# A change to a kernel

A Trainium2 kernel in raw Bass. Each change is traced through the code before it is run; then its result is given, and at the end why.

## The inputs

From the reference program:

~~~python
kernel_name = 'mk_flamingo_gated_d2_seqx_r8_696e46'
~~~

The reference program's inputs, by name, type and shape:

~~~text
x: float32 [4, 256, 256]
ctx_1024: float32 [4, 256, 128]
g_xattn: float32 [2]
g_ffn: float32 [2]
L0_xattn_Wq: float32 [128, 128]
L0_xattn_bq: float32 [128]
L0_xattn_Wk: float32 [128, 128]
L0_xattn_bk: float32 [128]
L0_ffn_w_gate_up: float32 [2048, 256]
L0_ffn_w_proj: float32 [256, 1024]
L1_xattn_in_proj_w: float32 [256, 128]
L1_xattn_conv_w: float32 [256, 4]
L1_xattn_conv_b: float32 [256]
L1_xattn_x_proj_w: float32 [40, 256]
L1_xattn_dt_proj_w: float32 [256, 8]
L1_xattn_dt_proj_b: float32 [256]
L1_xattn_A_log: float32 [256, 16]
L1_xattn_D: float32 [256]
L1_ffn_router_weight: float32 [256, 64]
L1_ffn_gate_proj: float32 [64, 256, 96]
L1_ffn_up_proj: float32 [64, 256, 96]
L1_ffn_down_proj: float32 [64, 96, 256]
~~~

## The kernel

This version passes the check below. Parts that the changes do not touch are left out, as marked.

~~~python
from contextlib import ExitStack
import numpy as np
import concourse.bass as bass
from concourse import mybir
ALU = mybir.AluOpType
ACT = mybir.ActivationFunctionType
AX = mybir.AxisListType
F32 = mybir.dt.float32
BF16 = mybir.dt.bfloat16
F16 = mybir.dt.float16
F32R = mybir.dt.float32r
I16 = mybir.dt.int16
I32 = mybir.dt.int32
P = 128
B, L, D, C = 4, 256, 256, 128
TOK = B * L
NT = TOK // P
# ... lines 18 to 22 left out
E, I, TOPK, CAP = 64, 96, 8, 128
HI, LO = 16, 8
assert CAP == P == HI * LO
GE = 8
GROUPS = ((0, 2), (2, E // GE))
FIRST = GROUPS[0][1] * GE
AT_ONCE = 1
RING = 16
PRE = 16
NX = 8
ROUNDS = E // NX
TAKEN = -3.0e38
LN_EPS = 1e-5
RMS_EPS = float(np.finfo(np.float32).eps)
# ... lines 37 to 42 stand in the diff
B_ROW = 32
PHASES = 4
STEPS = PHASES * DS
UNITS = STEPS // 4
ON_DVE = tuple(f for f in range(UNITS) if f % 4)
PAIRS = STEPS // 2
def part(ap, *dims, offset=0):
    return bass.AP(tensor=ap.tensor, offset=ap.offset + offset, ap=[list(ap.ap[0])] + [list(d) for d in dims])
def load_of_C(q):
    return q % (DS // 2) + (DS // 2) * (q // DS)
def silus_before(f):
    return sum(1 if g in ON_DVE else 2 for g in range(f))
class Semaphores:
    def __init__(self, sem):
# ... lines 57 to 81 left out
        self.cb_out = sem("cb_out")
# ... lines 83 to 110 left out
        self.m_ye = sem("m_ye")
# ... lines 112 to 156 left out
        self.ss_ps = sem("ss_ps")
        self.wpT_sb = sem("wpT_sb")
        self.y2_sb = sem("y2_sb")
        self.x3_ps = sem("x3_ps")
        self.x3_sb = sem("x3_sb")
        self.lg_ps = sem("lg_ps")
        self.pos_ps = sem("pos_ps")
        self.oh_ok = sem("oh_ok")
        self.tab_ps = sem("tab_ps")
        self.diag_ok = sem("diag_ok")
        self.idx_ps = sem("idx_ps")
        self.idx_step = sem("idx_step")
        self.m_xT_ps = sem("m_xT_ps")
# ... lines 170 to 175 stand in the diff
        self.coef_ok = sem("coef_ok")
        self.x2_sb = sem("x2_sb")
        self.r_top = sem("r_top")
        self.r_rep = sem("r_rep")
        self.r_slot = sem("r_slot")
        self.cb_sum = sem("cb_sum")
def build(nc, x, ctx_in, g_xattn, g_ffn, Wq, bq, Wk, bk, w_gate_up, w_proj, in_proj_w, conv_w, conv_b,
          x_proj_w, dt_proj_w, dt_proj_b, A_log, D_skip, router_w, gate_proj, up_proj, down_proj, out):
    with ExitStack() as stack:
        def sb(name, shape, dt=F32):
            return stack.enter_context(nc.sbuf_tensor(name, shape, dt))
        def sem(name):
            return stack.enter_context(nc.semaphore(name))
        bank = [stack.enter_context(nc.psum_tensor(f"bank{i}", [P, 512], F32)) for i in range(8)]
        bc_rows = nc.dram_tensor("bc_rows", [2 * DS, TOK], F32, kind="Internal").ap()
        routed = nc.dram_tensor("routed", [TOK, XW], F32, kind="Internal").ap()
        sums = nc.dram_tensor("sums", [NACC * AROWS, D], F32, kind="Internal").ap()
        x_res = sb("x_res", [P, NT, D])
# ... lines 194 to 204 left out
        tg = sb("tg", [P, 4])
# ... lines 206 to 228 left out
        wpT = sb("wpT", [P, HC, D])
# ... lines 230 to 236 left out
        ARENA = RING * (2 * 2 * I + D)
# ... lines 238 to 241 left out
        NQ = 16 * D + 2 * H
# ... lines 243 to 250 left out
        q_cols = (slice(0, 16 * D), slice(16 * D, NQ))
# ... lines 252 to 255 left out
        q_groups = (slice(0, 16 * D // GROUP), slice(16 * D // GROUP, NG))
# ... lines 257 to 268 left out
        ident = sb("ident", [P, P])
# ... lines 270 to 287 left out
        zero_f = sb("zero_f", [P, D])
# ... lines 289 to 291 left out
        d0, u0, s0 = delta[:, 0, 0:1], du[:, 0, 0:1], xs[:, 0, 0, :].bitcast(F32)
# ... lines 293 to 302 left out
        diag = part(s0, (GE * LO, GE), (GE, LO), (1, GE), offset=NT * E)
        rd = sb("rd", [P, GE, LO])
        lexp = part(s0, (1, GE * P // 2), offset=2 * NT * E).bitcast(F16).rearrange("p (g h l) -> p g h l", g=GE, h=HI)
        row1 = sb("row1", [P, E])
        fix = sb("fix", [P, E])
        row_i = sb("row_i", [P, E], I32)
        tok_i = sb("tok_i", [P, E], I32)
        xe = part(ssm_flat, (XW, NX), (1, XW))
        xeT = part(ssm_flat, (D, 2), (1, D), offset=2560)
        sg = part(ssm_flat, (P, 2), (1, I), offset=3072)
        hh = part(ssm_flat, (P, 2), (1, I), offset=3584)
        hhT = part(ssm_flat, (P, 2), (1, P), offset=4096)
        ye = part(ssm_flat, (D, NX), (1, D), offset=4608)
# ... lines 316 to 321 stand in the diff
        def of_gate():
            return bank[1][:, 0:I]
        def of_up():
            return bank[1][:, I:2 * I]
        def of_hidden():
            return bank[2][0:I, 0:P]
        def of_result():
            return bank[3][:, 0:D]
        def y_of(c, h):
            return bank[((0, 3), (6, 7))[c][h]][:, :]
        def x3_of(j):
            return bank[(5, 4, 0, 3)[j // 2]][:, (j % 2) * D:(j % 2) * D + D]
        tiles = "p a (b d) -> p (a b) d"
        acc_rows = [v.rearrange(tiles, d=D) for v in (delta[:, :, :], du[:, :, :], u[:, :, :], Bbc)]
        res = xnT[:, :, :].rearrange(tiles, d=D)
# ... lines 337 to 344 left out
        m_scatter = {k: sem(f"m_scatter{k}") for k in range(NX) if k not in ON_PE}
        ld_comb = [sem(f"ld_comb{k}") for k in range(4 * NACC)]
        block = stack.enter_context(nc.Block())
        halves = range(2)
        xn = [xw[:, j, 0:D] for j in range(NT)]
        def of_step(k):
            phase, n = k // DS, k % DS
            th, h = phase // 2, phase % 2
            return th, h, n, slice(th * 512, th * 512 + 512)
        @block.sync
        def _(sp):
            sp.dma_start(ctx_sb[:, :, :], ctx_in.rearrange("b (h p) c -> p (b h) c", p=P)).then_inc(s.ld_ctx, 16)
            sp.dma_start(w_small[:, :, :], in_proj_w.rearrange("(h p) d -> p h d", p=P)).then_inc(s.ld_inproj, 16)
            sp.dma_start(x_res[:, :, :], x.rearrange("b (h p) d -> p (b h) d", p=P)).then_inc(s.ld_x, 16)
            sp.dma_start(wq_sb[:, 0, :], Wq).then_inc(s.ld_wqk, 16)
            sp.dma_start(wq_sb[:, 1, :], Wk).then_inc(s.ld_wqk, 16)
            sp.dma_start(q_raw[:, 0:16 * D].rearrange("p (c d) -> p c d", d=D),
                         w_gate_up.rearrange("(c p) d -> p c d", p=P)).then_inc(s.ld_quant, 16)
            sp.dma_start(q_raw[:, 16 * D:NQ].rearrange("p (c d) -> p c d", d=H),
# ... lines 364 to 366 left out
            sp.dma_start(sums.rearrange("(p r) d -> p r d", p=P),
                         part(zero_f[:, :], (0, NACC * AROWS // P), (1, D))).then_inc(s.zfill, 16)
# ... lines 369 to 413 left out
            for c in range(2):
                t = slice(4 * c, 4 * c + 4)
                rows = routed.rearrange("(p j) n -> p j n", p=P)[:, t]
                sp.wait_ge(s.xn_sb, 2 * NT + 4 * c + 4)
                sp.dma_start(rows[:, :, 0:D], xw[:, t, 0:D]).then_inc(s.ld_routed, 16)
                sp.wait_ge(s.r_w, 2 * c + 2)
                sp.dma_start(rows[:, :, D:XW], xw[:, t, D:XW]).then_inc(s.ld_routed, 16)
            for k in range(2):
                sp.wait_ge(ld_moe[k], 48 * PRE // 4)
            sp.sem_inc(s.moe_ready, PRE // 2 - 1)
            with sp.Fori(PRE // 4, E // 4) as i:
                for b in range(2):
                    sp.wait_ge(s.m_y_ps, i * 4 + (2 * b + 2 - RING))
                    moe_load(b, i * 4 + 2 * b)
                    if b == 0:
                        sp.wait_ge(ld_moe[1], i * 48)
                    else:
                        sp.wait_ge(ld_moe[0], i * 48 + 48)
                    sp.sem_inc(s.moe_ready, 1)
            sp.wait_ge(ld_moe[1], 48 * (E // 4))
            sp.sem_inc(s.moe_ready, 1)
            def sum_load(a, t, done):
# ... lines 436 to 444 stand in the diff
                sp.wait_ge(s.cb_out, q + 1)
                sp.dma_start(out[q].rearrange("(h p) d -> p h d", p=P), res[:, 2 * q:2 * q + 2, :]).then_inc(s.st_out, 16)
            sp.wait_ge(s.st_out, 16 * B)
            sp.wait_ge(s.st_bc, 32)
            sp.wait_ge(s.zfill, 16)
        @block.gpsimd
        def _(pool):
            pool.memset(ident[:, :], 0.0).then_inc(s.c_fix, 1)
            pool.memset(ones_b[:, :], 1.0).then_inc(s.c_fix, 1)
            pool.memset(ones_f[:, :], 1.0).then_inc(s.c_fix, 1)
            pool.memset(mhalf[:, :], -0.5).then_inc(s.c_fix, 1)
            pool.memset(mean_f[:, :], 1.0 / D).then_inc(s.c_fix, 1)
            pool.wait_ge(s.c_fix, 5)
            pool.affine_select(out=ident[:, :], in_=ident[:, :], compare_op=ALU.not_equal, fill=1.0, base=0,
# ... lines 459 to 462 left out
            pool.tensor_copy(ident_b[:, :], ident[:, :]).then_inc(s.c_ident, 1)
# ... lines 464 to 468 left out
            others = [k for k in range(NX) if k not in ON_PE]
            for k in range(NX):
                plane = others.index(k) % NACC if k in others else 0
                pool.iota(part(sum_base[:, 0:1], (NX, ROUNDS), offset=k), [[0, ROUNDS]],
# ... lines 473 to 478 left out
            def ln_rstd(n, chunks=(0, 1)):
                for c in chunks:
                    t = slice(4 * c, 4 * c + 4)
                    pool.wait_ge(s.ln_stats, 16 * n - 8 + 8 * c)
                    pool.tensor_single_scalar(rstd[:, t], mv[:, t, 1], LN_EPS, op=ALU.add).then_inc(s.ln_v, 1)
# ... lines 484 to 490 left out
            def rest_of_du(h, t):
                pool.wait_ge(s.delta_sb, 2)
                pool.wait_ge(s.u_sb, 2)
                pool.tensor_tensor(du[:, h, t], delta[:, h, t], u[:, h, t], ALU.mult).then_inc(s.du_sb, 1)
            def rest_low(k):
                kc, c = k % 2, slice((k // 2) * 512, (k // 2) * 512 + 512)
# ... lines 497 to 500 left out
            def product(q):
# ... lines 502 to 507 left out
                pool.tensor_tensor(prod[:, a:b, :], hs[:, a:b, :], C_all[:, 2 * (q % 8):2 * (q % 8) + 2, :], ALU.mult).then_inc(s.prod_ok, 1)
            def pool_hidden(f):
# ... lines 510 to 513 left out
                pool.tensor_tensor(hT[f % 2], gate_sb, up_sb, ALU.mult).then_inc(s.h_ok, 1)
            def add_square(f):
                pool.wait_ge(s.hsq_ok, f + 1)
                pool.wait_ge(s.acc_ok, f + 2)
                pool.tensor_tensor(acc_sq[:, f // 8, :], acc_sq[:, f // 8, :], hsq[f % 2], ALU.add).then_inc(s.acc_ok, 1)
# ... lines 519 to 521 left out
            for f in range(UNITS - 1):
# ... lines 523 to 534 left out
                if f == 1:
                    rest_of_du(1, slice(0, TOK))
                if f == 2:
                    rest_of_du(0, slice(512, TOK))
# ... lines 539 to 543 left out
            def weights(c):
                t = slice(4 * c, 4 * c + 4)
                pool.wait_ge(s.r_mask, c + 1)
                pool.wait_ge(s.r_exp, 4 * c + 4)
                pool.tensor_tensor(xw[:, t, D:XW], prob[:, t, :], mask_b[:, t, :], ALU.mult).then_inc(s.r_w, 1)
            def share(c):
                t = slice(4 * c, 4 * c + 4)
                pool.wait_ge(s.r_w, 2 * c + 1)
                pool.wait_ge(s.r_topsum, 2 * c + 2)
                pool.tensor_tensor(xw[:, t, D:XW], xw[:, t, D:XW], part(rasum[:, 4 * c:4 * c + 1], (1, 4), (0, E)), ALU.mult).then_inc(s.r_w, 1)
            ln_rstd(4, (0,))
            weights(0)
            ln_rstd(4, (1,))
            share(0)
            weights(1)
            share(1)
            pool.iota(token, [[1, NT], [NT, P]], base=0, channel_multiplier=0,
                      allow_small_or_imprecise_dtypes=True).then_inc(s.m_oh, 1)
            pool.wait_ge(s.ld_routed, 64)
            def gather(e):
                k = e % NX
# ... lines 565 to 571 stand in the diff
                if scattered.index(e) >= NACC:
                    pool.wait_ge(m_scatter[before % NX], 16 * (before // NX + 1))
                pool.wait_ge(s.m_ye, e + 2)
                pool.indirect_dma_start(out=sums, out_offset=bass.IndirectOffsetOnAxis(ap=idx2[:, k, 1:2], axis=0),
                                        in_=ye[:, k, :], in_offset=None, compute_op=ALU.add).then_inc(m_scatter[k], 16)
            for e in range(NX):
# ... lines 578 to 590 stand in the diff
            act.dma_start(xp_sb, x_proj_w).then_inc(s.ld_ssmw, 16)
            act.dma_start(dtw_sb, dt_proj_w.rearrange("(h p) r -> p h r", p=P)).then_inc(s.ld_ssmw, 16)
            act.dma_start(conv_sb[:, :, :], conv_w.rearrange("(h p) k -> p h k", p=P)).then_inc(s.ld_cols, 16)
            act.dma_start(A_sb[:, :, :], A_log.rearrange("(h p) n -> p h n", p=P)).then_inc(s.ld_cols, 16)
            for k, v in enumerate((conv_b, dt_proj_b, D_skip)):
                act.dma_start(vec_rows[2 * k:2 * k + 2, :], v.rearrange("(h p) -> h p", p=P)).then_inc(s.ld_ssmw, 16)
            for k, v in enumerate((bq, bk)):
                act.dma_start(vec_rows[6 + k:7 + k, :], v.rearrange("(a p) -> a p", a=1)).then_inc(s.ld_ssmw, 16)
            for k, v in enumerate((g_xattn, g_ffn)):
                act.dma_start(gates[:, 2 * k:2 * k + 2], bass.AP(tensor=v.tensor, offset=v.offset, ap=[[0, P], [1, 2]])).then_inc(s.ld_cols, 16)
            NCOLS = 16 * 4
            act.wait_ge(s.c_pad, 1)
            for k in range(4):
                act.wait_ge(s.xin_ps, k + 1)
                act.activation(xin[:, k // 2, 2 * (k % 2):2 * (k % 2) + 2, DC - 1:], bank[(5, 6, 7, 0)[k]][:, :].rearrange("p (b l) -> p b l", l=L),
                               ACT.Copy).then_inc(s.xin_sb, 1)
            act.wait_ge(s.wT_ps, 2)
            act.wait_ge(s.c_pad, 2)
            for dst, n, src in ((0, DR, 0), (DR, DS, DR + DS)):
                act.activation(xprojT[:, :, dst:dst + n], part(bank[2][:, 0:1], (XD, 2), (1, n), offset=DI + src), ACT.Copy)
            act.activation(xprojT[:, :, B_ROW:B_ROW + DS], part(bank[2][:, 0:1], (XD, 2), (1, DS), offset=DI + DR), ACT.Copy).then_inc(s.wT_sb, 1)
            act.wait_ge(s.wT_ps, 3)
            act.activation(dtT[:, :], bank[3][0:DR, 0:DI], ACT.Copy).then_inc(s.wT_sb, 1)
            act.activation(cols[:, :], bank[3][:, DI:DI + 8], ACT.Copy).then_inc(s.wT_sb, 1)
            act.wait_ge(s.wT_ps, 4)
            act.activation(wqkT[:, :, :], part(bank[4][:, 0:1], (C, 2), (1, C)), ACT.Copy).then_inc(s.wT_sb, 1)
            act.wait_ge(s.ld_cols, NCOLS)
            act.activation(tg[:, :], gates[:, :], ACT.Tanh).then_inc(s.tg_sb, 1)
            act.activation(A_sb[:, :, :], A_sb[:, :, :], ACT.Exp).then_inc(s.Aneg, 1)
            act.wait_ge(s.Aneg, 1)
            act.activation(A_sb[:, :, :], A_sb[:, :, :], ACT.Copy, scale=-1.0).then_inc(s.Aneg, 1)
# ... lines 622 to 629 left out
            for k in range(4):
                act.wait_ge(s.xn1T_ps, k + 1)
                act.activation(xnT[:, k % 2, (k // 2) * 512:(k // 2) * 512 + 512], bank[(5, 6, 7, 0)[k]][:, :], ACT.Copy).then_inc(s.xn1T_sb, 1)
# ... lines 633 to 639 left out
            for c in range(2):
                for j in range(4 * c, 4 * c + 4):
                    act.wait_ge(s.att_r, 1)
                    act.activation(att[:, j, :], att[:, j, :], ACT.Copy, scale=rasum[:, j:j + 1]).then_inc(s.att_n, 1)
                act.wait_ge(s.xd_ps, c + 1)
                act.activation(xdbl[:, c * 512:(c + 1) * 512], bank[5 + c][0:XR, :], ACT.Copy).then_inc(s.xd_sb, 1)
# ... lines 646 to 648 left out
            for b in range(B):
                act.wait_ge(s.attT_ps, b + 1)
                act.activation(attT[:, 2 * b:2 * b + 2, :], bank[1 + b][:, :].rearrange("p (a m) -> p a m", m=L), ACT.Copy).then_inc(s.attT_sb, 1)
            def normalised_rows(c):
                act.wait_ge(s.nmr_ok, c + 1)
                for j in range(4 * c, 4 * c + 4):
                    act.activation(xn[j], x_res[:, j, :], ACT.Identity, bias=nmr[:, j:j + 1], scale=rstd[:, j:j + 1]).then_inc(s.xn_sb, 1)
# ... lines 656 to 669 left out
            for h in halves:
                act.activation(skip_diag[:, h, :], ident[:, :], ACT.Copy, scale=cols[:, 4 + h:5 + h]).then_inc(s.skip_ok, 1)
            normalised_rows(1)
            def keep_quantised(k):
# ... lines 674 to 676 left out
                act.activation(dst, src, ACT.Copy).then_inc(s.quantT_sb, 1)
            def keep_high(k):
                kc, c = k % 2, slice((k // 2) * 512, (k // 2) * 512 + 512)
                act.wait_ge(s.xn2T_ps, k + 1)
                act.wait_ge(s.q_step, 8)
                act.activation(xs[:, 0, kc, c], bank[1 + k][:, :], ACT.Copy).then_inc(s.xs_hi, 1)
            def keep_middle(k):
                kc, c = k % 2, slice((k // 2) * 512, (k // 2) * 512 + 512)
                act.wait_ge(s.xs_rest, k + 1)
                act.activation(xs[:, 1, kc, c], xnT[:, kc, c], ACT.Copy).then_inc(s.xs_mid, 1)
            def keep_du(p):
# ... lines 688 to 690 left out
                act.activation(bank[5][:, :], du[:, p % 2, (p // 2) * 512:(p // 2) * 512 + 512], ACT.Copy).then_inc(s.du_ps, 1)
            def keep_project_weights(k):
                act.wait_ge(s.quantT_ps, 5 + k)
                act.wait_ge(s.st_bc, 32)
                act.activation(wpT[:, :, k * P:k * P + P], bank[1 + k][:, :].bitcast(BF16).rearrange("p (a m) -> p a m", m=P), ACT.Copy).then_inc(s.wpT_sb, 1)
# ... lines 696 to 709 left out
            def keep_y(p):
                act.wait_ge(s.sum_ok, DS * (p + 1))
                act.activation(y_buf[:, p % 2, (p // 2) * 512:(p // 2) * 512 + 512], bank[3][:, :], ACT.Copy).then_inc(s.y_sb, 1)
            def keep_projection():
                for k in range(2):
                    act.wait_ge(s.proj_ok, 8)
                    act.activation(xw[:, 2 * k:2 * k + 2, 0:D], bank[1 + k][:, :].rearrange("p (a m) -> p a m", m=D), ACT.Copy).then_inc(s.po_copy, 1)
# ... lines 717 to 727 left out
            for f in range(UNITS):
# ... lines 729 to 738 left out
                if f not in ON_DVE:
                    act.activation(up_sb, bank[0][:, :], ACT.Copy).then_inc(s.silu_ok, 1)
# ... lines 741 to 754 left out
            def keep_x2(c):
                for kc in range(2):
                    act.wait_ge(s.xn4T_ps, 2 * c + kc + 1)
                    act.activation(x2T[:, kc, c * 512:c * 512 + 512], bank[6 + kc][:, :], ACT.Copy).then_inc(s.xn4T_sb, 1)
            def gate_z(c):
                act.wait_ge(s.nmr_ok, c + 3)
                for j in (4 * c, 4 * c + 2, 4 * c + 1, 4 * c + 3):
                    act.activation(xnT[:, j % 2, (j // 2) * L:(j // 2) * L + L], x_res[:, j, :], ACT.Silu,
# ... lines 763 to 777 left out
            for q, k in enumerate((5, 4, 0, 3)):
                act.activation(x_res[:, 2 * q:2 * q + 2, :], bank[k][:, :].rearrange("p (j d) -> p j d", d=D), ACT.Copy).then_inc(s.x3_sb, 1)
            act.sem_inc(s.m_hT, 1)
            act.sem_inc(s.m_ye, 1)
            act.sem_inc(s.m_xT, 1)
            def take_input(k, e):
                act.wait_ge(s.m_xT_ps, e + 1)
                act.activation(xeT[:, k % 2, :], of_input(), ACT.Copy).then_inc(s.m_xT, 1)
            def act_turned(k):
                act.activation(hhT[0:I, k % 2, :], of_hidden(), ACT.Copy).then_inc(s.m_hT, 1)
            def act_result(k, n):
                act.wait_ge(s.m_y_ps, n)
                act.wait_ge(s.idx_ok, n)
                act.activation(ye[:, k, :], of_result(), ACT.Copy).then_inc(s.m_ye, 1)
# ... lines 792 to 800 left out
                        act_turned(k)
                        act_result(k, k + 1)
                    if not (first and k < AT_ONCE + 2):
                        act_result((k - 2) % NX, e - 1)
                    if not (first and k < AT_ONCE + 1):
                        act.wait_ge(s.m_hT_ps, e + 1)
                        act_turned((k - 1) % NX)
            take_input(0, 0)
            act_experts(0, first=True)
            with act.Fori(1, ROUNDS - 1) as i:
                act_experts(i)
            act_experts(ROUNDS - 1, last=True)
            act_result(NX - 2, E - 1)
# ... lines 814 to 819 stand in the diff
            pe.wait_ge(s.ld_ctx, 16)
            for j in range(NT):
                ins = pe.transpose(bank[j // 4][:, (j % 4) * P:(j % 4) * P + P], ctx_sb[:, j, :], ident[:, :])
                if j % 4 == 3:
                    ins.then_inc(s.ctxT_ps, 1)
            pe.wait_ge(s.ld_inproj, 16)
            for h in halves:
                ins = pe.transpose(bank[5][:, h * P:h * P + P], w_small[:, h, :], ident[:, :])
            ins.then_inc(s.wT_ps, 1)
            pe.wait_ge(s.ctxT_sb, 3)
            for k in range(4):
                pe.matmul(bank[(5, 6, 7, 0)[k]][:, :], inprojT[:, (k // 2) * P:(k // 2) * P + P], ctxT[:, (k % 2) * 512:(k % 2) * 512 + 512],
                          start=True, stop=True).then_inc(s.xin_ps, 1)
            pe.wait_ge(s.ld_ssmw, 16 * 7)
            for h in halves:
                ins = pe.transpose(bank[2][:, DI + h * XD:DI + h * XD + XD], xp_sb[:, h * P:h * P + P], ident[0:XD, 0:XD])
            ins.then_inc(s.wT_ps, 1)
            for h in halves:
                pe.transpose(bank[3][0:DR, h * P:h * P + P], dtw_sb[:, h, :], ident[:, :])
            ins = pe.transpose(bank[3][:, DI:DI + 8], vec_rows, ident[0:8, 0:8])
            ins.then_inc(s.wT_ps, 1)
            pe.wait_ge(s.ld_wqk, 32)
            for h in halves:
                ins = pe.transpose(bank[4][:, h * P:h * P + P], wq_sb[:, h, :], ident[:, :])
            ins.then_inc(s.wT_ps, 1)
            def transpose_tokens(n, banks, done, halves=(0, 1)):
                for c in halves:
                    for kc in range(2):
                        for j in range(4):
                            pe.wait_ge(s.xn_sb, NT * (n - 1) + 4 * c + j + 1)
                            ins = pe.transpose(bank[banks[2 * c + kc]][:, j * P:j * P + P], xw[:, 4 * c + j, kc * P:kc * P + P], ident[:, :])
# ... lines 851 to 867 left out
            for b in range(B):
                for kh in halves:
                    for qh in halves:
                        pe.wait_ge(s.att_n, 2 * b + qh + 1)
                        ins = pe.transpose(bank[1 + b][:, kh * L + qh * P:kh * L + qh * P + P], att[:, 2 * b + qh, kh * P:kh * P + P], ident[:, :])
# ... lines 873 to 888 left out
            qv = q_r[:, q_cols[0]].rearrange("p (c d) -> p c d", d=D)
# ... lines 890 to 905 left out
            def sum_state(a, first=False):
                for t in range(4):
                    ins = pe.matmul(bank[3][:, t * P:t * P + P], prod[:, a, t * P:t * P + P], ident[:, :], start=first and t == 0, stop=False,
                                    is_transpose=True, skip_group_check=True)
# ... lines 910 to 916 left out
            def sum_late(f):
# ... lines 918 to 923 left out
                if f % 4 == 1:
                    p = f // 4
                    pe.wait_ge(s.skip_ok, 2)
                    for t in range(4):
                        a = (p // 2) * 512 + t * P
                        pe.matmul(bank[3][:, t * P:t * P + P], u[:, p % 2, a:a + P], skip_diag[:, p % 2, :], start=False, stop=False, skip_group_check=True)
            def project(f):
                pe.wait_ge(s.h_ok, f + 1)
                for t in range(4):
                    ins = pe.matmul(bank[1 + t // 2][:, (t % 2) * D:(t % 2) * D + D], hT[f % 2][:, t * P:t * P + P], wpT[:, f % 8, :],
                                    start=False, stop=False, skip_group_check=True)
                ins.then_inc(s.proj_ok, 1)
            def zero(banks):
                for k in banks:
                    pe.matmul(bank[k][:, :], zeros_b[:, 0:P], zeros_b[:, :], start=True, stop=False, skip_group_check=True)
# ... lines 939 to 989 left out
            def turn_x2(c):
# ... lines 991 to 993 left out
                for kc in range(2):
                    for j in range(4 * c, 4 * c + 4):
                        pe.wait_ge(s.x2_sb, j + 1)
                        ins = pe.transpose(bank[6 + kc][:, (j % 4) * P:(j % 4) * P + P], x_res[:, j, kc * P:kc * P + P], ident[:, :])
                    ins.then_inc(s.xn4T_ps, 1)
            def own_part(c):
                pe.wait_ge(s.xn4T_sb, 2 * c + 2)
                for j in range(4 * c, 4 * c + 4):
                    if j == 6:
                        pe.wait_ge(s.y_sb, 4)
                    for kc in range(2):
                        pe.matmul(x3_of(j)[:, kc * P:kc * P + P], x2T[:, kc, j * P:j * P + P], ident[:, :], start=j % 2 == 0 and kc == 0, stop=False,
                                  is_transpose=True, skip_group_check=True)
            def logits_of_x2(c):
                pe.wait_ge(s.x2_sb, 6 + 2 * c)
                pe.wait_ge(s.xn4T_sb, 2 * c + 2)
                for j in range(4 * c, 4 * c + 4):
                    for kc in range(2):
                        pe.matmul(bank[1 + c][:, (j % 4) * E:(j % 4) * E + E], x2T[:, kc, j * P:j * P + P], router_sb[:, kc, :],
                                  start=kc == 0 and j % 4 == 0, stop=False, skip_group_check=True)
            def logits_of_y(c):
                pe.wait_ge(s.y2_sb, 2 * c + 2)
                for j in range(4 * c, 4 * c + 4):
                    for h in halves:
                        ins = pe.matmul(bank[1 + c][:, (j % 4) * E:(j % 4) * E + E], u[:, h, j * P:j * P + P], router_sb[:, h, :],
                                        start=False, stop=h == 1, skip_group_check=True)
                ins.then_inc(s.lg_ps, 1)
            def add_y(c):
                for j in range(4 * c, 4 * c + 4):
                    for h in halves:
                        ins = pe.matmul(x3_of(j)[:, h * P:h * P + P], u[:, h, j * P:j * P + P], ident[:, :], start=False, stop=h == 1, is_transpose=True, skip_group_check=True)
# ... lines 1025 to 1031 left out
            def turn_y(c):
                pe.wait_ge(s.y_sb, 4)
                pe.wait_ge(s.xn4T_sb, 4 * c)
                for h in halves:
                    for t in range(4):
                        ins = pe.transpose(y_of(c, h)[:, t * P:t * P + P], y_buf[:, h, c * 512 + t * P:c * 512 + t * P + P], ident[:, :])
# ... lines 1038 to 1068 left out
            pe.wait_ge(s.idx_step, 1)
            pe.wait_ge(s.x3_sb, 4)
            pe.sem_inc(s.m_hT_ps, 1)
            def turn_input(k, landed):
                pe.wait_ge(m_gather[k], landed)
                for t in range(2):
                    ins = pe.transpose(of_input()[:, t * P:t * P + P], part(xe[:, k, 0:1], (2, P), offset=t), ident[:, :])
                ins.then_inc(s.m_xT_ps, 1)
            def turn_hidden(k, e):
                pe.wait_ge(s.m_hh, e + 2)
                pe.transpose(of_hidden(), hh[:, k % 2, :], ident[:, :]).then_inc(s.m_hT_ps, 1)
            def down(k, slot, e, first=False):
                pe.wait_ge(s.m_hT, e + 2)
# ... lines 1082 to 1100 stand in the diff
                        pe.wait_ge(s.moe_ready, i * (NX // 2) + (k // 2 + 1))
                    e = i * NX + k
                    slot = (i * NX) % RING + k
                    pe.wait_ge(s.m_xT, e + 2)
                    if not (first and k < 1):
                        pe.wait_ge(s.m_hh, e + 1)
                    for t in range(2):
                        ins = pe.matmul(bank[1][:, 0:2 * I], xeT[:, k % 2, t * P:t * P + P], w_gu[:, :, bass.ds(slot, 1), t * I:(t + 1) * I],
                                        start=t == 0, stop=t == 1)
                    ins.then_inc(s.m_gu_ps, 1)
                    if not (last and k == NX - 1):
                        turn_input((k + 1) % NX, i * 16 + (16 if k < NX - 1 else 32))
                    if first and k < AT_ONCE:
# ... lines 1114 to 1126 left out
                        pe.wait_ge(s.idx_step, 6)
                        zero((7,))
                    if not (first and k < 6):
                        place_of_step(k, i)
                    if first and k == 6:
                        by_slot(1)
            turn_input(0, 16)
            pe_experts(0, first=True)
            with pe.Fori(1, ROUNDS - 1) as i:
                pe_experts(i)
            pe_experts(ROUNDS - 1, last=True)
            down(NX - 2, RING - 2, E - 2)
            turn_hidden(NX - 1, E - 1)
# ... lines 1140 to 1150 stand in the diff
                for j in range(4 * c, 4 * c + 4):
                    dve.wait_ge(s.ln_r, 2 * n - 1 + j // 4)
                    dve.tensor_scalar(xn[j], x_res[:, j, :], mv[:, j, 0:1], rstd[:, j:j + 1], ALU.subtract, ALU.mult).then_inc(s.xn_sb, 1)
            def statistics(n, update=None, updated=None, chunks=(0, 1)):
                for c in chunks:
                    if update:
                        for j in range(4 * c, 4 * c + 4):
                            update(j)
                    for j in range(4 * c, 4 * c + 4):
                        if update:
                            dve.wait_ge(updated, j + 1)
                        dve.bn_stats(stats[:, j, :], x_res[:, j, :]).then_inc(s.ln_stats, 1)
                    for j in range(4 * c, 4 * c + 4):
                        dve.wait_ge(s.ln_stats, 16 * (n - 1) + 4 * c + j + 1)
                        dve.bn_aggr(mv[:, j, :], stats[:, j, :]).then_inc(s.ln_stats, 1)
            def mean_over_deviation(n, c):
                t = slice(4 * c, 4 * c + 4)
                dve.wait_ge(s.ln_r, 2 * n - 1 + c)
                dve.scalar_tensor_tensor(out=nmr[:, t], in0=mv[:, t, 0], scalar=-1.0, in1=rstd[:, t], op0=ALU.mult, op1=ALU.mult).then_inc(s.nmr_ok, 1)
# ... lines 1170 to 1180 left out
            def convolve(h):
                dve.wait_ge(s.xin_sb, 2 * h + 2)
                ub = u[:, h, :].rearrange("p (b l) -> p b l", l=L)
                for k in range(DC):
                    src = xin[:, h, :, k:k + L]
                    if k == 0:
                        dve.tensor_scalar(ub, src, conv_sb[:, h, 0:1], cols[:, h:h + 1], ALU.mult, ALU.add).then_inc(s.conv, 1)
                    else:
                        dve.wait_ge(s.conv, 4 * h + k)
                        dve.scalar_tensor_tensor(out=ub, in0=src, scalar=conv_sb[:, h, k:k + 1], in1=ub, op0=ALU.mult, op1=ALU.add).then_inc(s.conv, 1)
            def scales(part2):
                g = q_groups[part2]
                dve.wait_ge(s.q_cast, part2 + 1)
                dve.tensor_reduce(q_sum[:, g], qg[:, g, :], AX.X, ALU.add).then_inc(s.q_scales, 1)
                dve.wait_ge(s.q_scales, 2 * part2 + 1)
                dve.tensor_scalar(q_scale[:, g, :], part(q_sum[:, g.start:g.start + 1], (1, g.stop - g.start), (0, 2)), 1.0 / GROUP, 1e-8, ALU.mult, ALU.max).then_inc(s.q_scales, 1)
# ... lines 1197 to 1202 left out
            def restored(part2):
                t = q_cols[part2]
                dve.wait_ge(s.q_step, 2 * part2 + 2)
                dve.tensor_tensor(q_v[:, t], q_v[:, t], q_abs[:, t], ALU.add).then_inc(s.q_step, 1)
            def quantised(part2):
# ... lines 1208 to 1210 left out
                dve.tensor_tensor(q_sign[:, t], q_sign[:, t], q_m[:, t], ALU.mult).then_inc(s.q_step, 1)
                dve.wait_ge(s.q_step, 2 * part2 + 7)
                dve.tensor_tensor(q_r[:, t], q_v[:, t], q_sign[:, t], ALU.mult).then_inc(s.q_step, 1)
# ... lines 1214 to 1227 left out
            def softplus_rest(h, meanwhile):
                dve.wait_ge(s.sp_exp, h + 1)
                dve.tensor_scalar(Bbc[:, h, :], delta[:, h, :], 1.0, None, ALU.add).then_inc(s.sp_c, 1)
                dve.wait_ge(s.sp_c, 3 * h + 1)
                dve.scalar_tensor_tensor(out=Bbc[:, h, :], in0=Bbc[:, h, :], scalar=-1.0, in1=delta[:, h, :], op0=ALU.add, op1=ALU.subtract).then_inc(s.sp_c, 1)
# ... lines 1233 to 1237 left out
            def x1(j):
                dve.wait_ge(s.xm_ps, 2 * (j // 2) + 2)
                dve.scalar_tensor_tensor(out=x_res[:, j, :], in0=bank[1 + j // 2][:, (j % 2) * L:(j % 2) * L + L], scalar=tg[:, 0:1],
                                         in1=x_res[:, j, :], op0=ALU.mult, op1=ALU.add).then_inc(s.x1_sb, 1)
# ... lines 1242 to 1245 left out
            for h in halves:
                dve.wait_ge(s.sp_c, 3 * h + 3)
                dve.wait_ge(s.sp_ln, h + 1)
                dve.tensor_tensor(delta[:, h, :], Cbc[:, h, :], Bbc[:, h, :], ALU.add).then_inc(s.delta_sb, 1)
# ... lines 1250 to 1252 left out
            for k in range(4):
                kc, c = k % 2, slice((k // 2) * 512, (k // 2) * 512 + 512)
# ... lines 1255 to 1259 left out
            dve.tensor_tensor(bank[5][:, :], delta[:, 0, 0:512], u[:, 0, 0:512], ALU.mult).then_inc(s.du_ps, 1)
            dve.wait_ge(s.quantT_sb, 2)
            def mean_squares(c, src):
                dve.wait_ge(s.ss_ps, c + 1)
                dve.tensor_scalar(ssum[:, 4 * c:4 * c + 4], src[:, 0:4], 1.0 / H, RMS_EPS, ALU.mult, ALU.add).then_inc(s.ss_sb, 1)
            def state(k):
# ... lines 1266 to 1272 left out
                dve.tensor_tensor(x[:, :], bank[5][:, :], B_buf[q % 3][:, k % 2, :], ALU.mult).then_inc(s.dBu_ok, 1)
# ... lines 1274 to 1277 left out
                dve.tensor_tensor_scan(hs[:, k % 4, :], dA[:, k % 3, :], x[:, :], 0.0, ALU.mult, ALU.add).then_inc(s.scan_ok, 1)
            def hidden(f):
# ... lines 1280 to 1283 left out
                dve.tensor_tensor(hT[f % 2], gate_sb, bank[0][:, :], ALU.mult).then_inc(s.h_ok, 1)
# ... lines 1285 to 1297 left out
            def coefficient(c, n):
# ... lines 1299 to 1303 left out
                dve.tensor_scalar(coef[:, 4 * c:4 * c + 4], rinv[:, 4 * c:4 * c + 4], tg[:, 2:3], None, ALU.mult).then_inc(s.coef_ok, 1)
                dve.wait_ge(s.coef_ok, n)
            def x2(c):
                for j in range(4 * c, 4 * c + 4):
                    dve.scalar_tensor_tensor(out=x_res[:, j, :], in0=xn[j] if c == 0 else bank[1 + j // 2 - 2][:, (j % 2) * D:(j % 2) * D + D], scalar=coef[:, j:j + 1], in1=x_res[:, j, :], op0=ALU.mult, op1=ALU.add).then_inc(s.x2_sb, 1)
# ... lines 1309 to 1315 left out
            def x2_of(j):
                return x_res[:, j, :]
# ... lines 1318 to 1320 left out
            dve.tensor_tensor(prod[:, 2:4, :], hs[:, 2:4, :], C_all[:, DS - 2:DS, :], ALU.mult).then_inc(s.last_ok, 1)
# ... lines 1322 to 1329 left out
            dve.tensor_reduce(d_e[:, :], ident[:, :].rearrange("p (a b) -> p b a", b=GE), AX.X, ALU.add).then_inc(s.diag_ok, 1)
            dve.tensor_reduce(d_hi[:, :], ident[:, :].rearrange("p (a b) -> p a b", b=GE), AX.X, ALU.add).then_inc(s.diag_ok, 1)
            dve.wait_ge(s.diag_ok, 2)
            dve.tensor_copy(d_eh[:, :], d_e[:, :]).then_inc(s.diag_ok, 1)
            def gated(c, h):
                dve.wait_ge(s.y_turned, 2 * c + h + 1)
                dve.wait_ge(s.z_sb, 4 * c + 2 * h + 2)
                c2 = slice(c * 512, c * 512 + 512)
                dve.scalar_tensor_tensor(out=u[:, h, c2], in0=y_of(c, h), scalar=tg[:, 1:2], in1=xnT[:, h, c2], op0=ALU.mult, op1=ALU.mult).then_inc(s.y2_sb, 1)
# ... lines 1339 to 1343 left out
            def select(c):
                t = slice(4 * c, 4 * c + 4)
# ... lines 1346 to 1354 left out
                dve.tensor_scalar(pos[:, t, :], rep[:, t, :], 0.5 * TAKEN, 4096.0, ALU.is_ge, ALU.mult).then_inc(s.r_slot, 1)
            def shifts(c):
                t = slice(4 * c, 4 * c + 4)
                mean_over_deviation(4, c)
                dve.scalar_tensor_tensor(out=nmax[:, t], in0=top8[:, t, 0], scalar=-1.0, in1=rstd[:, t], op0=ALU.mult, op1=ALU.mult).then_inc(s.r_sub, 1)
            def top_sum(c):
                t = slice(4 * c, 4 * c + 4)
                dve.wait_ge(s.r_w, 2 * c + 1)
                dve.tensor_reduce(asum[:, t], xw[:, t, D:XW], AX.X, ALU.add).then_inc(s.r_topsum, 1)
# ... lines 1364 to 1372 left out
            dve.tensor_tensor(pos[:, :, :], pos[:, :, :], bank[7][:, :].rearrange("p (j e) -> p j e", e=E), ALU.add).then_inc(s.r_slot, 1)
            dve.wait_ge(s.r_slot, 3)
            dve.tensor_scalar(hi_i, pos_row, 0.125, -3.5 * 0.125, ALU.mult, ALU.add).then_inc(s.r_slot, 1)
# ... lines 1376 to 1378 left out
            dve.scalar_tensor_tensor(out=lo_h, in0=hi_i, scalar=-8.0, in1=pos_row, op0=ALU.mult, op1=ALU.add).then_inc(s.r_slot, 1)
            def match_first():
# ... lines 1381 to 1389 left out
                dve.tensor_tensor(v, v, part(row_of[:, 0, 0:1], (0, LO), (E, NT), (1, FIRST)), ALU.mult).then_inc(s.oh_ok, 1)
# ... lines 1391 to 1395 left out
            def match_lo():
# ... lines 1397 to 1401 left out
                dve.tensor_tensor(v, v, part(row_of[:, 0, 0:1], (0, LO), (E, NT), (1, (g1 - g0) * GE)), ALU.mult).then_inc(s.oh_ok, 1)
            def diagonals(a, steps=(0, 1, 2)):
                g0, g1 = GROUPS[a]
                n, g = g1 - g0, slice(g0, g1)
                if 0 in steps:
                    dve.wait_ge(s.tab_ps, a + 1)
                    dve.tensor_tensor(diag[:, g], bank[6 + a][:, g0 * GE * LO:g1 * GE * LO].rearrange("p (g l e) -> p g l e", g=n, l=LO),
                                      part(d_e[:, 0:1], (0, n), (0, LO), (1, GE)), ALU.mult).then_inc(s.diag_ok, 1)
                if 1 in steps:
                    dve.wait_ge(s.diag_ok, 4 + 3 * a)
                    dve.tensor_reduce(rd[:, g, :], diag[:, g], AX.X, ALU.add).then_inc(s.diag_ok, 1)
                if 2 in steps:
                    dve.wait_ge(s.diag_ok, 5 + 3 * a)
                    dve.tensor_tensor(lexp[:, g], part(rd[:, g0, 0:1], (LO, n), (0, HI), (1, LO)),
                                      part(d_hi[:, 0:1], (0, n), (1, HI), (0, LO)), ALU.mult).then_inc(s.diag_ok, 1)
            def rows(a):
                t = slice(GROUPS[a][0] * GE, GROUPS[a][1] * GE)
                dve.wait_ge(s.idx_ps, a + 1)
                if a == 0:
                    dve.tensor_scalar(idx2[:, :, 0], bank[6][:, 0:NX], -1.0, 0.0, ALU.add, ALU.max).then_inc(s.m_idx, NX)
                dve.tensor_copy(row1[:, t], bank[6 + a][:, t]).then_inc(s.idx_step, 1)
                dve.wait_ge(s.idx_step, 5 * a + 1)
                dve.tensor_scalar(tok_i[:, t], row1[:, t], -1.0, 0.0, ALU.add, ALU.max).then_inc(s.idx_step, 1)
                dve.tensor_scalar(fix[:, t], row1[:, t], 0.0, spare_row[:, 0:1], ALU.is_equal, ALU.mult).then_inc(s.idx_step, 1)
                dve.wait_ge(s.idx_step, 5 * a + 3)
                dve.scalar_tensor_tensor(out=fix[:, t], in0=row1[:, t], scalar=-1.0, in1=fix[:, t], op0=ALU.add, op1=ALU.add).then_inc(s.idx_step, 1)
                dve.wait_ge(s.idx_step, 5 * a + 4)
                dve.tensor_tensor(row_i[:, t], fix[:, t], sum_base[:, t], ALU.add).then_inc(s.idx_step, 1)
# ... lines 1430 to 1440 left out
            def places_of(b, e):
                dve.tensor_scalar(places[:, b, :, :].rearrange("p j m -> p (j m)"), token, part(fix[:, 0:1], (1, 1), offset=e), None,
                                  ALU.is_equal).then_inc(s.m_oh, 1)
            def two_parts(b, k, count):
                y, hi, lo = ye[:, k, :], ye_parts[:, b, 0, :], ye_parts[:, b, 1, :]
                dve.tensor_copy(hi, y).then_inc(s.m_oh, 1)
                dve.wait_ge(s.m_oh, count + 2)
                dve.tensor_tensor(lo, y, hi, ALU.subtract).then_inc(s.m_oh, 1)
            def dve_experts(i, first=False, last=False):
                for k in range(NX):
# ... lines 1451 to 1454 left out
                    dve.scalar_tensor_tensor(out=hh[:, k % 2, :], in0=sg[:, k % 2, :], scalar=part(xe[:, k, 0:1], (1, 1), offset=D + e),
                                             in1=of_up(), op0=ALU.mult, op1=ALU.mult).then_inc(s.m_hh, 1)
                    if k not in ON_PE and not first:
                        dve.wait_ge(m_scatter[k], i * 16)
# ... lines 1459 to 1463 left out
                    if k % 2 == 1 and not (first and k < 5):
                        if first:
                            dve.wait_ge(s.m_oh, 1)
                        else:
                            dve.wait_ge(s.m_placed, i * 8 + (k - 7))
                        b = ((k - 5) // 2) % 2
                        places_of(b, e - PLACED_LATE)
                        dve.wait_ge(s.m_ye, e - 2)
                        two_parts(b, (k - PLACED_LATE) % NX, i * 12 + (3 * k - 15) // 2 + 1)
                    if not last:
                        dve.wait_ge(s.m_hh, i * NX + (k + 2))
                        dve.tensor_copy(idx2[:, k, 0:1], tok_i[:, bass.ds(i * NX + (k + NX), 1)]).then_inc(s.m_idx, 1)
            dve_experts(0, first=True)
# ... lines 1477 to 1500 stand in the diff
        "L1_ffn_down_proj"]
def kernel(**inputs):
    import concourse.bacc as bacc
    from concourse.bass_utils import run_bass_kernel_spmd
    nc = bacc.Bacc("TRN2", target_bir_lowering=False, num_devices=1)
    arrays, args = {}, []
    for name in _INS:
        a = np.ascontiguousarray(inputs[name])
        arrays[f"in_{name}"] = a
        args.append(nc.dram_tensor(f"in_{name}", a.shape, mybir.dt.from_np(a.dtype), kind="ExternalInput").ap())
    args.append(nc.dram_tensor("out_x", (B, L, D), F32, kind="ExternalOutput").ap())
    build(nc, *args)
    r = run_bass_kernel_spmd(nc, [arrays], core_ids=[0])
    return r.results[0]["out_x"]
~~~

## The check

Each version is built for the chip and then run in the instruction-level simulator with its race detector on. The run must end, and the outputs must be finite and agree with the reference within bounds. A version can fail by a data race, a semaphore race, a deadlock, NaN or inf, wrong values, a read of memory that it has not written, or a refusal by the build. The simulator fills memory that was never written with NaN and refuses most reads of bytes that still belong to an earlier tile.

## Change 1, to the kernel above

~~~diff
--- before.py
+++ after.py
@@ -37,6 +37,8 @@
 NACC = 2
 ON_PE = (1, 3, 5, 7)
 PLACED_LATE = 4
+PLACED_TOO = E - 2
+SETS = E // 2 + 1
 AROWS = TOK + P
 XW = D + E
 XR = 48
@@ -170,6 +172,8 @@
         self.m_hh = sem("m_hh")
         self.m_oh = sem("m_oh")
         self.m_placed = sem("m_placed")
+        self.acc_sb = sem("acc_sb")
+        self.acc_turned = sem("acc_turned")
         self.m_xT = sem("m_xT")
         self.q_step = sem("q_step")
         self.xs_mid = sem("xs_mid")
@@ -316,6 +320,7 @@
         idx2 = sb("idx2", [P, NX, 2], I32)
         token = part(xin[:, 0, 0, 0:1], (1, TOK // 2)).bitcast(F16)
         places = nc.alloc_sbuf_tensor_at("places", [P, 2, NT, P], F32R, offset=at_wgu).ap()
+        acc_T = part(s0, (1024, 2), (512, 2), (1, 512))
         ye_parts = nc.alloc_sbuf_tensor_at("ye_parts", [P, 2, 2, D], F32R, offset=at_ffn).ap()
         def of_input():
             return bank[0][:, 0:D]
@@ -436,9 +441,9 @@
                 src = sums[a * AROWS:a * AROWS + TOK, :].rearrange("(p j) d -> p j d", j=NT)
                 sp.dma_start(acc_rows[a][:, t], src[:, t]).then_inc(done, 16)
             others = [k for k in range(NX) if k not in ON_PE]
-            for a in range(NACC):
+            for a in (1, 0):
                 for k in others[a::NACC]:
-                    sp.wait_ge(m_scatter[k], 16 * ROUNDS)
+                    sp.wait_ge(m_scatter[k], 16 * (ROUNDS if k != PLACED_TOO % NX else ROUNDS - 1))
                 for q in range(4):
                     sum_load(a, slice(2 * q, 2 * q + 2), ld_comb[4 * a + q])
             for q in range(4):
@@ -565,7 +570,7 @@
                 pool.wait_ge(s.m_idx, e + 1)
                 pool.indirect_dma_start(out=xe[:, k, :], out_offset=None, in_=routed,
                                         in_offset=bass.IndirectOffsetOnAxis(ap=idx2[:, k, 0:1], axis=0)).then_inc(m_gather[k], 16)
-            scattered = [e for e in range(E) if e % NX not in ON_PE]
+            scattered = [e for e in range(E) if e % NX not in ON_PE and e != PLACED_TOO]
             def scatter(e):
                 k = e % NX
                 before = scattered[scattered.index(e) - NACC]
@@ -578,13 +583,13 @@
                 gather(e)
             pool.wait_ge(s.zfill, 16)
             for e in range(E):
-                if e % NX not in ON_PE:
+                if e in scattered:
                     scatter(e)
                 if e + NX < E:
                     gather(e + NX)
             for k in range(NX):
                 if k not in ON_PE:
-                    pool.wait_ge(m_scatter[k], 16 * ROUNDS)
+                    pool.wait_ge(m_scatter[k], 16 * (ROUNDS if k != PLACED_TOO % NX else ROUNDS - 1))
                 pool.wait_ge(m_gather[k], 16 * ROUNDS)
         @block.scalar
         def _(act):
@@ -814,6 +819,10 @@
             act.wait_ge(s.m_hT_ps, E + 1)
             act_turned(NX - 1)
             act_result(NX - 1, E)
+            for t in range(2):
+                act.wait_ge(s.m_placed, E + 1 + t)
+                for h in range(2):
+                    act.activation(acc_T[:, h, t, :], bank[4 + 2 * h + t][:, :], ACT.Copy).then_inc(s.acc_sb, 1)
         @block.tensor
         def _(pe):
             pe.wait_ge(s.c_ident, 1)
@@ -1082,19 +1091,18 @@
                 if not first:
                     pe.wait_ge(s.m_ye, e + 1)
                 pe.matmul(of_result(), hhT[0:I, k % 2, :], w_dn[:, bass.ds(slot, 1), :], start=True, stop=True).then_inc(s.m_y_ps, 1)
-            def place(b, tiles):
-                for j in tiles:
+            def place(b, channels=(0, 1), tokens=(0, 1)):
+                for h in channels:
                     for c in range(2):
-                        ins = pe.matmul(bank[4 + j // 2][:, (j % 2) * D:(j % 2) * D + D], places[:, b, j, :], ye_parts[:, b, c, :],
-                                        start=False, stop=False, skip_group_check=True)
+                        for t in tokens:
+                            ins = pe.matmul(bank[4 + 2 * h + t][:, :], ye_parts[:, b, c, h * P:h * P + P], places[:, b, 4 * t:4 * t + 4, :],
+                                            start=False, stop=False, skip_group_check=True)
                 ins.then_inc(s.m_placed, 1)
             def place_of_step(k, i):
                 b = (k // 2 + 1) % 2
                 if k % 2 == 0:
                     pe.wait_ge(s.m_oh, i * 12 + (3 * k // 2 - 5))
-                    place(b, range(4))
-                else:
-                    place(b, range(4, 8))
+                place(b, (k % 2,))
             def pe_experts(i, first=False, last=False):
                 for k in range(NX):
                     if k % 2 == 0:
@@ -1140,11 +1148,21 @@
             down(NX - 1, RING - 1, E - 1)
             for k in range(2):
                 place_of_step(k, ROUNDS)
-            pe.wait_ge(s.m_oh, 1 + 3 * E // 2 - 3)
-            place(0, range(8))
-            pe.wait_ge(s.m_oh, 1 + 3 * E // 2)
+            pe.wait_ge(s.m_oh, 1 + 3 * (SETS - 2))
+            place(0)
+            pe.wait_ge(s.m_oh, 1 + 3 * (SETS - 1))
+            place(1)
+            pe.wait_ge(s.m_oh, 1 + 3 * SETS)
+            for t in range(2):
+                place(0, tokens=(t,))
+            pe.wait_ge(s.m_ye, E + 1)
             for q in range(4):
-                place(1, (2 * q, 2 * q + 1))
+                t = q // 2
+                pe.wait_ge(s.acc_sb, 2 * t + 2)
+                for j in (2 * q, 2 * q + 1):
+                    for h in range(2):
+                        ins = pe.transpose(bank[q][:, (j % 2) * D + h * P:(j % 2) * D + h * P + P], acc_T[:, h, t, (j % 4) * P:(j % 4) * P + P], ident[:, :])
+                ins.then_inc(s.acc_turned, 1)
         @block.vector
         def _(dve):
             def normalise(n, c):
@@ -1477,24 +1495,31 @@
             with dve.Fori(1, ROUNDS - 1) as i:
                 dve_experts(i)
             dve_experts(ROUNDS - 1, last=True)
-            dve.wait_ge(s.m_placed, E - 6)
-            places_of(0, E - 3)
-            dve.wait_ge(s.m_ye, E - 1)
-            two_parts(0, NX - 3, 1 + 3 * (E // 2 - 2))
-            dve.wait_ge(s.m_placed, E - 4)
-            places_of(1, E - 1)
-            dve.wait_ge(s.m_ye, E + 1)
-            two_parts(1, NX - 1, 1 + 3 * (E // 2 - 1))
+            def late_set(n, b, e, placed):
+                dve.wait_ge(s.m_placed, placed)
+                places_of(b, e)
+                dve.wait_ge(s.m_ye, e + 2)
+                two_parts(b, e % NX, 1 + 3 * n)
+            def add_plane(a, quarters):
+                for q in quarters:
+                    t = slice(2 * q, 2 * q + 2)
+                    dve.wait_ge(ld_comb[4 * a + q], 16)
+                    if a == 0:
+                        dve.wait_ge(s.cb_sum, q + 1)
+                    dve.scalar_tensor_tensor(out=res[:, t], in0=acc_rows[a][:, t], scalar=tg[:, 3:4], in1=(res if a == 0 else x_res)[:, t],
+                                             op0=ALU.mult, op1=ALU.add).then_inc(s.cb_sum, 1)
+            late_set(SETS - 3, 0, E - 3, E - 6)
+            add_plane(1, (0, 1))
+            late_set(SETS - 2, 1, E - 2, E - 4)
+            add_plane(1, (2, 3))
+            late_set(SETS - 1, 0, E - 1, E - 2)
+            add_plane(0, range(4))
             for q in range(4):
                 t = slice(2 * q, 2 * q + 2)
-                dve.wait_ge(s.m_placed, E - 2 + q)
-                dve.scalar_tensor_tensor(out=res[:, t], in0=bank[4 + q][:, :].rearrange("p (j d) -> p j d", d=D), scalar=tg[:, 3:4], in1=x_res[:, t], op0=ALU.mult, op1=ALU.add).then_inc(s.cb_sum, 1)
-            for a in range(NACC):
-                for q in range(4):
-                    t = slice(2 * q, 2 * q + 2)
-                    dve.wait_ge(ld_comb[4 * a + q], 16)
-                    dve.wait_ge(s.cb_sum, 4 * a + q + 1)
-                    dve.scalar_tensor_tensor(out=res[:, t], in0=acc_rows[a][:, t], scalar=tg[:, 3:4], in1=res[:, t], op0=ALU.mult, op1=ALU.add).then_inc(s.cb_sum if a < NACC - 1 else s.cb_out, 1)
+                dve.wait_ge(s.acc_turned, q + 1)
+                dve.wait_ge(s.cb_sum, 5 + q)
+                dve.scalar_tensor_tensor(out=res[:, t], in0=bank[q][:, :].rearrange("p (j d) -> p j d", d=D), scalar=tg[:, 3:4], in1=res[:, t],
+                                         op0=ALU.mult, op1=ALU.add).then_inc(s.cb_out, 1)
 _INS = ["x", "ctx_1024", "g_xattn", "g_ffn", "L0_xattn_Wq", "L0_xattn_bq", "L0_xattn_Wk", "L0_xattn_bk", "L0_ffn_w_gate_up",
         "L0_ffn_w_proj", "L1_xattn_in_proj_w", "L1_xattn_conv_w", "L1_xattn_conv_b", "L1_xattn_x_proj_w", "L1_xattn_dt_proj_w",
         "L1_xattn_dt_proj_b", "L1_xattn_A_log", "L1_xattn_D", "L1_ffn_router_weight", "L1_ffn_gate_proj", "L1_ffn_up_proj",
~~~

### Trace

1. The diff, hunk by hunk.
   - Constants: `PLACED_TOO` = 62, `SETS` = 33.
   - Semaphores: `acc_sb` and `acc_turned` are added.
   - `acc_T`: a 2048-word fp32 view at the base of `xs`.
   - SP: loads plane 1 before plane 0. The scatter target for slot 62 % 8 = 6 becomes 16·7.
   - Pool: expert 62 leaves `scattered`, and the final waits change to match.
   - ACT: a tail of two waits on `m_placed` and four copies from banks 4 to 7 into `acc_T`.
   - PE: `place` now writes channels by tokens into bank 4+2h+t. The tail is rewritten, with transposes into banks 0 to 3.
   - DVE: the tail is rewritten as three late sets, the two planes and four quarters.

2. Does the scatter bookkeeping stay consistent? Slot 6 is used by experts 6, 14, ..., 62, so without 62 there are 7 scatters and 112 increments. 16·(ROUNDS-1) = 112, in both the SP and Pool waits. For e=60 the predecessor is `scattered[-1-2]`; the list ends ...,56,58,60, so it is 56, in slot 0, and the wait is 16·8 = 128, which expert 56 reaches. The planes go by `others.index(k) % NACC`: slots 0 and 4 are plane 0, slots 2 and 6 are plane 1. `others[1::2]` gives (2, 6), loaded first. Consistent.

3. Is the new `place` legal and right in value? `ye_parts[:, b, c, h*P:h*P+P]` is a 128-column stationary operand. `places[:, b, 4*t:4*t+4, :]` streams 4·128 = 512 columns. The result is one full bank of 512 fp32 values, which is the limit. Both operands are F32R in SBUF, as before. The output is channel on the partition and token tile j, member m on the column. The contraction runs over the slots in either form, so the value is the transpose of the old one.

4. Zeroing: even steps write h=0, banks 4 and 5; odd steps write h=1, banks 6 and 7. The old code wrote `range(4)` to banks 4 and 5 and `range(4, 8)` to banks 6 and 7, at the same steps. `zero((7,))` follows `idx_step` 6, which is the first increment of `rows(1)` after its five in `rows(0)`, and it is printed before `place_of_step`. The zeroing of banks 4 to 6 is left out, but the step at which each bank is first touched has not moved.

5. Counting `m_oh`. The iota gives 1 and each set gives 3. After set n the value is 1+3(n+1). PE waits for 1+3·31 = 94 (set 30 ready), 1+96 = 97 (set 31) and 1+99 = 100 (set 32). DVE makes sets 0 to 29 in `dve_experts`: the last round at k=7 places expert 59, which is set 29. The three `late_set` calls pass n = 30, 31, 32 with buffers 0, 1, 0. In `two_parts` the wait is 1+3n+2, reached after `places_of` and the `hi` copy. All closed.

6. Counting `m_placed` on PE. `ins.then_inc(s.m_placed, 1)` stands after the loops of `place`, so one call gives one increment.
   - Round 0: `if not (first and k < 6)` admits k=6 and k=7, giving 2.
   - Rounds 1 to 6 through `Fori` and round 7: 8 each, 56 in all, giving 58.
   - `for k in range(2): place_of_step(k, ROUNDS)`: 60. Sets 0 to 29 are complete.
   - `place(0)`: 61. `place(1)`: 62.
   - `place(0, tokens=(0,))`: 63. `place(0, tokens=(1,))`: 64.

7. Do the old waits agree with that count? The old tail waited for `E - 2 + q`, so 62 to 65. From 60, the old `place(0, range(8))` gave 61 and the four quarter calls gave 62, 63, 64, 65. They match exactly. The loop wait `i * 8 + (k - 7)` at i=1, k=1 is 2, exactly set 0's two increments before buffer 0 is reused. A hidden preset on the semaphore would have let those waits pass one step early, so 60 stands.

8. Do the new DVE waits on `m_placed` agree? `late_set(..., E - 6)` = 58: set 28 has left buffer 0. E-4 = 60: set 29 has left buffer 1. E-2 = 62: sets 30 and 31 are placed, and PE reaches that without needing set 32. No cycle here.

9. The new ACT wait is `act.wait_ge(s.m_placed, E + 1 + t)`, so 65 for t=0 and 66 for t=1. The largest value PE produces by its own tail is 64. Could PE increment again later? What follows on PE is `pe.wait_ge(s.m_ye, E + 1)`, then `pe.wait_ge(s.acc_sb, 2 * t + 2)`, then transposes that increment only `acc_turned`. No printed line there raises `m_placed`, and no other queue prints an increment of it.

10. Following it on. ACT stops at `m_placed >= 65` with the value at 64. `acc_sb` is incremented only by the copies behind that wait and stays 0. PE stops at `acc_sb >= 2`. `acc_turned` stays 0, so DVE, after `add_plane(0, range(4))`, stops at `acc_turned >= 1`. `cb_out` stays 0, so SP stops at `s.cb_out >= 1` and no output DMA is issued. Four queues are stuck for ever at these waits.

11. The remaining places. `cb_sum`: plane 1 gives 1 to 4, and plane 0 waits q+1 and gives 5 to 8. The last loop waits 5+q. Each wait covers its own quarter on the in-order queue. `m_ye` starts at 1 and ends at 65, so the wait `E + 1` for the last result copy out of bank 3 is reachable. `late_set` for 62 waits 64, also reachable.

12. `acc_T` covers words 0 to 2047 of `xs`. `diag` starts at word 512 and `lexp` at 1024, both used in the first round's index work. Other views in that region are in left-out lines. Their use would matter only after the ACT wait, which is not passed.

13. Weighing: the scatter counts, set counts and matmul shapes hold. The ACT threshold of 65 against a final count of 64 is met on every schedule, before any copy into `acc_T` and before any output. The forecast is a hang at ACT's first new wait.

Verdict before the run: it deadlocks (chance of passing: 4 in 100).

### Result

The version deadlocked.

~~~text
DeadlockException: Deadlock detected!
simulate(): machine quiescent with 41 timeline(s) still parked — deadlock:
  core 0 I-1748: parked on SemWait { wait: SyncWait { sync_type: semaphore, id: 215, ant_name: Some("m_placed"), wait_mode: sem_ge_imm, wait_value: Some(65), wait_reg: None }, receive_overhead_ns: 8 }
  core 0 I-335: parked on SemWait { wait: SyncWait { sync_type: semaphore, id: 125, ant_name: Some("cb_out"), wait_mode: sem_ge_imm, wait_value: Some(1), wait_reg: None }, receive_overhead_ns: 0 }
  core 0 I-3530: parked on SemWait { wait: SyncWait { sync_type: semaphore, id: 216, ant_name: Some("acc_sb"), wait_mode: sem_ge_imm, wait_value: Some(2), wait_reg: None }, receive_overhead_ns: 29 }
[cut]
~~~

## Trying a fix

Step 9 found it: the printed wait on `m_placed` for 65 is ACT's first tail wait, and step 6 ends at 64. Those for `acc_sb` 2 and `cb_out` 1 follow from it. The repair can name 63 and 64, the values after each token half.

~~~diff
--- before.py
+++ after.py
@@ -821,5 +821,5 @@
             act_result(NX - 1, E)
             for t in range(2):
-                act.wait_ge(s.m_placed, E + 1 + t)
+                act.wait_ge(s.m_placed, E - 1 + t)
                 for h in range(2):
                     act.activation(acc_T[:, h, t, :], bank[4 + 2 * h + t][:, :], ACT.Copy).then_inc(s.acc_sb, 1)
~~~

The last two `place` calls raise `m_placed` to 63 and 64, so each pair of copies starts once banks 4 and 6, then 5 and 7, are complete. `acc_sb` then reaches 2 and 4, and `acc_turned` reaches 4. The first fault may have hidden a clash of `acc_T` with views of `xs` in left-out lines, or a wrong value in the transposed sums. The printed counts and layouts agree, so a pass is likely. Chance of passing: 90 in 100.

The patched version passed the check.

The run confirms that the waits for 63 and 64 are met and that the new tail then ends with values within bounds; the patched version was not run on a chip. The patch cures the fault. Each pair of copies starts when its two banks hold their last sums, so the overlap with the second token half stays and nothing of the change is given up. The printed code shows no other threshold above its total.

## Why change 1 failed

A wait for at least a count is never met when the threshold lies above the total of all increments; here that total comes from the code's own arithmetic. Before the change, the highest wait of the tail, 65, equalled the final count of `m_placed`. A chip would hang as well: the Trainium skill's page on debugging hangs names unsatisfiable semaphore waits as a cause (not run on a chip).

The trace in hindsight. Steps 6, 9 and 10 decided it and hold: the total, the threshold above it and the stall that follows. Step 4 rested partly on left-out zeroing lines for banks 4 to 6, and step 12 left other views of the `xs` region open. The patched version keeps `acc_T` and the new bank layout and passed, which settles both doubts for the simulator only.

To carry over. When calls that increment a semaphore are regrouped, recount the final total and compare every threshold on that semaphore, new or kept, with it.
